# Two transformer layers: causal and ReLU-kernel attention with expert feed-forward stages

A Trainium2 kernel in raw Bass, and a series of changes to it. Each change is traced through the code, then its result is given.

The kernel runs the six entries of `STAGES` over eight chunks of 512 tokens, with PE, ACT, DVE, Pool and a DMA queue ordered by counted semaphores. In `attn0` each chunk has `NS0` = 20 fills, and three `pair` buffers of two PSUM banks each take turns holding scores by query and scores by key. DVE reduces the scores by query to row maxima eight fills ahead, and DMAs place the negated maxima in spare rows of `q_st`. The matmuls by key then yield shifted scores, ACT applies `Exp`, Pool zeroes future keys with `affine_select`, and PE accumulates the value products in `bank6`. A column of ones in `v_st` delivers the softmax denominator, which `take_half` inverts and multiplies in.

## The inputs

The reference program's inputs, by name, type and shape:

~~~text
L0_attn_x: float32 [8, 512, 128]
L0_attn_Wq: float32 [128, 128]
L0_attn_Wk: float32 [128, 128]
L0_attn_Wv: float32 [128, 128]
L0_attn_Wo: float32 [128, 128]
L0_attn_bo: float32 [128]
L0_ffn_Wr: float32 [128, 32]
L0_ffn_br: float32 [32]
L0_ffn_Wg_s: float32 [128, 64]
L0_ffn_bg_s: float32 [64]
L0_ffn_Wu_s: float32 [128, 64]
L0_ffn_bu_s: float32 [64]
L0_ffn_Wd_s: float32 [64, 128]
L0_ffn_bd_s: float32 [128]
L0_ffn_Wg: float32 [32, 128, 64]
L0_ffn_bg: float32 [32, 64]
L0_ffn_Wu: float32 [32, 128, 64]
L0_ffn_bu: float32 [32, 64]
L0_ffn_Wd: float32 [32, 64, 128]
L0_ffn_bd: float32 [32, 128]
L1_attn_w_qkv: float32 [128, 384]
L1_attn_w_out: float32 [128, 128]
L1_attn_b_out: float32 [128]
L1_attn_gamma: float32 [128]
L1_attn_beta: float32 [128]
L1_ffn_W1: float32 [8, 128, 512]
L1_ffn_b1: float32 [8, 512]
L1_ffn_W2: float32 [8, 512, 128]
L1_ffn_b2: float32 [8, 128]
L1_ffn_Wr: float32 [128, 8]
L1_ffn_br: float32 [8]
~~~

## The kernel

This version passes the check below. Parts that the changes do not touch are left out, as marked.

~~~python
from contextlib import ExitStack
import numpy as np
import concourse.bass as bass
from concourse import mybir
ALU = mybir.AluOpType
ACT = mybir.ActivationFunctionType
AX_X = mybir.AxisListType.X
F32 = mybir.dt.float32
F32R = mybir.dt.float32r
BF16 = mybir.dt.bfloat16
U32 = mybir.dt.uint32
P = 128
D = 128
NB, S = 8, 512
NT = S // P
H, HD = 16, 8
E0, K0, I0 = 32, 8, 64
NP = E0 // 2
NPS = NP + 1
E1, I1 = 8, 512
HC = I1 // P
NJ = E1 * HC
LN_EPS = 1e-5
KERN_EPS = 1e-6
SCALE = float(HD) ** -0.5
NPART = 3
GQ = D // HD
QK_ROWS = 6 * HD
# ... lines 29 to 32 left out
WO = 3
BG, BU, BDS, BR0, B1, B2, BR1 = 0, NPS, 2 * NPS, 2 * NPS + 1, 2 * NPS + 2, 2 * NPS + 2 + NJ, 2 * NPS + 2 + NJ + E1
NBIAS = BR1 + 1
C_ID, C_NEG, C_NEGT, C_SEL0, C_SEL1 = 0, P, 2 * P, 3 * P, 3 * P + NP * P
NCONST = C_SEL1 + E1 * P
C_OSEL = NCONST
NCONST_ALL = C_OSEL + 4 * (HD + 1)
STAGES = ("ffn0", "attn0", "ffn0", "ffn1", "attn1", "ffn1")
FIRST1 = 3
LAG = 3
NH0, NH1 = 5, 4
NHID = 3
NW1_LOADS = 4
LOAD1 = NW1 * P // (NW1_LOADS * NB)
VC = HD + 1
QUAD = 4
NQ = H // QUAD
NBLK = S // 32
ONE = 1
ROUND = 16
DOWNS = ("down0", "down1", "down2")
TAIL = {
# ... lines 55 to 68 left out
QKV_STEPS = (("pool", "keep"), ("pe", "q"), ("act", "q_hi"), ("dve", "q_lo"), ("pe", "k"), ("act", "k_hi"), ("dve", "k_lo"), ("pe", "v"), ("act", "v_out"))
NORM_STEPS = (("dve", "ln"), ("pool", "rstd"), ("dve", "xn"), ("pe", "turn"), ("act", "hi"), ("dve", "lo"))
ROUTE_STEPS = (("pe", "logits"), ("act", "lgT"), ("pe", "lg"), ("act", "aff"), ("dve", "top_a"), ("act", "exp"), ("dve", "top_b"), ("pe", "wT"), ("act", "wT_out"))
PREP = {
# ... lines 73 to 77 left out
QKV_AT = {
# ... lines 79 to 83 left out
FIRST_PUT = {"ffn0": 16, "ffn1": 25}
W1_AT = (10, 12, 14, 16)
PC = 32
NROW = 3
PRING = 3
NS1 = NQ * NT
NF = 5
NS0 = NQ * NF
AHEAD = 8
NPAIR = 3
HEAD_ORDER = (0, 2, 1, 3)
ACT_THIRD = (0, 2, 4, 6, 8, 10)
HALF_AT = {"attn0": 13, "attn1": 9}
PUT_AT = {"attn0": (11, 13, 18, 3), "attn1": (9, 10, 13, 1)}
Q_FILLS = ((0, ((3, 0),)), (1, ((3, 0),)), (0, ((2, 0), (0, 384))), (1, ((2, 0), (0, 384))), (None, ((1, 0),)))
K_FILLS = ((0, ((0, 0),)), (1, ((0, 0),)), (0, ((1, P), (3, 0))), (1, ((1, P), (3, 0))), (None, ((2, 0),)))
LOAD = 1024
class Steps:
    def __init__(self, sem, per):
        self.sem, self.per = sem, per
    def begin(self, visit):
        self.base, self.k = visit * self.per, 0
    def mark(self, ins):
        ins.then_inc(self.sem, 1)
        self.k += 1
        return self.base + self.k
    def end(self):
        assert self.k == self.per, (self.k, self.per)
SLOTS = {"ffn0": NPS, "attn0": NS0, "ffn1": NJ, "attn1": NS1}
BIAS_AT = 10
# ... lines 114 to 130 left out
def act_heads(n):
    return (0, 1, 3) if n in ACT_THIRD else (0, 1)
def build(nc, x_in, w0, w1, wa, biases, bd3, rows, consts, out, scratch, mixed):
    nc.disable_value_cache = True
    ctx = ExitStack()
    with ctx:
        def sb(name, shape, dt, stack=ctx):
            return stack.enter_context(nc.sbuf_tensor(name, shape, dt))
        def sem(name):
            return ctx.enter_context(nc.semaphore(name))
# ... lines 141 to 188 left out
        pair = [ctx.enter_context(nc.psum_tensor(f"pair{i}", [P, 2, S], F32)) for i in range(NPAIR)]
        bank6, bank7 = (ctx.enter_context(nc.psum_tensor(f"bank{i}", [P, S], F32)) for i in (6, 7))
# ... lines 191 to 240 left out
        class Chunk:
            def __init__(self, s, c):
                self.s, self.c, self.kind = s, c, STAGES[s]
                fixed = isinstance(c, int)
                self.first, self.last = fixed and c == 0, fixed and c == NB - 1
                self.very_first = self.first and s == 0
                self.causal = self.kind == "attn0"
                self.layer = 0 if self.causal else 1
                self.mem = {"attn0": mem0, "attn1": mem1}.get(self.kind)
                self.next_kind = STAGES[s + 1] if s + 1 < len(STAGES) else ""
                self.g_positive = not (self.first and STAGES[:s].count(self.kind) == 0)
            def stages_before(self, kind):
                return sum(a[:len(kind)] == kind for a in STAGES[:self.s])
            @property
            def G(self):
                return self.s * NB + self.c
            @property
            def g(self):
                return self.stages_before(self.kind) * NB + self.c
            @property
            def gf(self):
                return self.stages_before("ffn") * NB + (self.c if self.kind[:3] == "ffn" else 0)
            @property
            def ga(self):
                return self.stages_before("attn") * NB + self.c
            @property
            def parity(self):
                return self.c % 2
            @property
            def half(self):
                return 0 if self.kind[:4] == "attn" else self.parity
            def before(self):
                if self.first:
                    return Chunk(self.s - 1, NB - 1) if self.s else None
                return Chunk(self.s, self.c - 1)
            def after(self):
                if self.last:
                    return Chunk(self.s + 1, 0) if self.s + 1 < len(STAGES) else None
                return Chunk(self.s, self.c + 1)
        def settle(eng):
            if eng.engine not in passed:
                passed[eng.engine] = sem(f"passed{len(passed)}")
            eng.sem_inc(passed[eng.engine], 1)
        def products(eng, o, w_hi_, w_lo_, v_hi, v_lo, start=True, stop=True, **kw):
            eng.matmul(o, w_hi_, v_hi, start=start, stop=False, **kw)
            eng.matmul(o, w_hi_, v_lo, start=False, stop=False, **kw)
            return eng.matmul(o, w_lo_, v_hi, start=False, stop=stop, **kw)
        def reader(i, ring, n):
            if i >= ring:
                return i - ring + 1
            return max(r for r in range(n) if r % ring == i) + 1 - n
        def slot_steps(table, who, slot):
            return [step for at, engine, step in table if engine == who and at == slot]
        def prep_table(body_kind, kind):
            norm, route = PREP[body_kind]
            steps = [(at, *step) for at, step in zip(norm, NORM_STEPS)]
            if kind[:3] == "ffn":
                return steps + [(at, *step) for at, step in zip(route, ROUTE_STEPS)]
            put = [(FIRST_PUT[body_kind], "pool", "put")] if body_kind in FIRST_PUT else []
            steps += [(at, *step) for at, step in zip(QKV_AT[body_kind], QKV_STEPS) if step[1] != "keep" or kind == "attn1"]
            return put + steps
        def run(eng, who, prep, tail_, main, between=None):
# ... lines 303 to 327 left out
        def xs_of(ch):
            return x[:, bass.ds(ch.c * NT, NT), :]
        def tail_bank(ch):
            return bank[4] if ch.kind == "attn1" and not ch.last else bank7
        def row_of(i):
            return row[:, i, :].unsqueeze(1).broadcast_to([P, NT, D])
        def filled(ch, k):
            n, kind = k // 2, k % 2
            if kind:
                return p0_full, ch.g * NS0 + n + 1
            return s_used, ch.g * NS0 + n + AHEAD + 1
        def last_reader(ch, k):
            for b in range(k - 1, -1, -1):
                if b % NPAIR == k % NPAIR and (b % 2 or not ch.last or b // 2 + AHEAD < NS0):
                    return filled(ch, b)
            if ch.first:
                n = max(n for n in range(-AHEAD, 0) if 2 * n % NPAIR == k % NPAIR)
                return filled(ch, 2 * n)
            b = max(b for b in range(2 * NS0) if b % NPAIR == k % NPAIR)
            return filled(ch.before(), b)
        def pe_prep(eng, step, ch):
# ... lines 349 to 367 left out
            if step == "lg":
                eng.wait_ge(lgT_ready, ch.gf + 1)
                settle(eng)
                for t in range(NT):
                    ins = eng.transpose(bank7[:, t * ne:(t + 1) * ne], lgT[0:ne, t * P:(t + 1) * P], ident[0:ne, 0:ne])
# ... lines 373 to 393 left out
        def down0(eng, ch, p):
            eng.wait_ge(hi_ready, ch.g * NPS + p + 1)
            eng.wait_ge(lo_ready, ROUND + ch.g * NPS + p + 1)
            if p == 0 and ch.g_positive:
                eng.wait_ge(yT_ready, ch.g)
            products(eng, bank[5][:, :], w0_hi[:, DOWN0 + p, :], w0_lo[:, DOWN0 + p, :],
                     h_hi[:, p % NH0, :], h_lo[:, p % NH0, :], start=(p == 0), stop=False).then_inc(h_used, 1)
            if p == NPS - 1:
                for j in range(NPART):
                    ins = eng.matmul(bank[5][:, :], bd_parts[:, j, :], wT[:, ch.parity, :], start=False, stop=(j == NPART - 1))
                ins.then_inc(y_ps, 1)
# ... lines 405 to 417 left out
        def pv0(eng, ch, quad, part):
# ... lines 419 to 424 left out
            eng.wait_ge(p0_masked, ch.g * NS0 + quad * NF + (2, 4, 5)[part])
            for kb in ((0,), (1, 3), (2,))[part]:
                q0 = kb * P
                for j in range(QUAD):
                    fill = (j // 2, 2 + j // 2, 4)[part]
                    at = (0, P if kb == 1 else 0, 256 * (j // 2))[part]
                    ins = eng.matmul(bank6[PC * j:PC * (j + 1), q0:S], mem0.v_st[:, kb, quad, j, :],
                                     probs0[:, fill, j % 2, at:at + S - q0], start=(quad % 2 == 0 and kb == 0),
                                     stop=(quad % 2 == 1 and kb == 2), skip_group_check=True)
            ins.then_inc(pv0_done, 1)
        def pv1(eng, ch, n):
            quad, kb, i = n // NT, n % NT, ch.g * NS1 + n
            if kb == 0:
                eng.wait_ge(v_put, NQ * ch.ga + quad + 1)
            if kb == 0 and quad % 2 == 0:
                eng.wait_ge(o_turned, 2 * ch.ga - 1 + quad // 2)
            for j in range(QUAD):
                eng.wait_ge(p1_ready[j], ROUND + i + 1)
                ins = eng.matmul(bank[5 + quad // 2][PC * j:PC * (j + 1), :], mem1.v_st[:, kb, quad, j, :],
                                 probs[:, n % PRING, j, :], start=(n % 8 == 0), stop=(n % 8 == 7))
            ins.then_inc(pv1_done, 1)
# ... lines 446 to 490 left out
        def weight(eng, ch, p):
            if p == 0:
                eng.wait_ge(wT_ready, ch.gf + 1)
            eng.wait_ge(hid_ready, ROUND + ch.g * NPS + (p if p else -1))
            eng.matmul(bank[4][:, :], cbf[0:NPART * E0, C_SEL0 + p * P:C_SEL0 + (p + 1) * P], wT[:, ch.parity, :],
                       start=True, stop=True).then_inc(wb_ready, 1)
        def pe_ffn1(eng, ch, j):
            if j == 0 and ch.s == FIRST1 and ch.first:
                eng.wait_ge(w1_lo_done, ONE + NW1_LOADS * NB)
                eng.wait_ge(silu_ready, ROUND + ch.gf * NPS)
                eng.wait_ge(prod_ready, ROUND + ch.gf * NPS)
                eng.wait_ge(hid_ready, ROUND + ch.gf * NPS)
            eng.wait_ge(hid1_ready, ROUND + ch.g * NJ + reader(j, 3, NJ))
            products(eng, bank[j % 3][:, :], w1_hi[:, UP1 + j, :], w1_lo[:, UP1 + j, :],
                     xnT_hi[:, ch.half, :], xnT_lo[:, ch.half, :]).then_inc(u1_ready, 1)
            if j % HC == 1:
                e = j // HC
                if e == 0:
                    eng.wait_ge(wT_ready, ch.gf + 1)
                eng.wait_ge(rb_ready, ROUND + ch.g * E1 + e)
                eng.matmul(bank[4][:, :], cbf[0:NPART * E1, C_SEL1 + e * P:C_SEL1 + (e + 1) * P],
                           wT[0:NPART * E1, ch.parity, :], start=True, stop=True).then_inc(rb_ps, 1)
            if j >= LAG:
                down1(eng, ch, j - LAG)
        def heads_in(fill):
            which = Q_FILLS[fill][0]
            return ((0, 1), (2, 3)) if which is None else ((2 * which, 2 * which + 1),)
        def scores_by_query(eng, ch, f, b, heads):
            quad, fill = f // NF, f % NF
            if fill == 0:
                eng.wait_ge(st_in[quad], 32 * (ch.ga + 1))
            first_half = fill == NF - 1 and heads[0] == 0
            if fill == NF - 1 and not first_half:
                eng.wait_ge(s_half, NQ * ch.g + quad + 1)
            at0 = 256 * (heads[0] // 2) if fill == NF - 1 else 0
            for j in heads:
                rows_ = slice(PC * j, PC * j + NROW * HD)
                for i, (qt, at) in enumerate(Q_FILLS[fill][1]):
                    w, at = (qt + 1) * P, at + at0
                    eng.matmul(pair[b][:, j % 2, at:at + w], mem0.q_st[rows_, quad, qt * P:(qt + 1) * P],
                               mem0.k_st[rows_, quad, 0:w], start=(i == 0), stop=True, skip_group_check=True)
            for j in heads:
                at, n = ((384, 1), (384, 1), (256, 2), (256, 2), (at0 + 128, 1))[fill]
                ins = eng.matmul(pair[b][:, j % 2, at:at + n * P], identb, neg if n == 1 else neg.unsqueeze(1).broadcast_to([P, 2, P]),
                                 start=False, stop=True, skip_group_check=True)
            ins.then_inc(s_half if first_half else s_ready, 1)
        def scores_by_key(eng, ch, f, b, heads):
            quad, fill = f // NF, f % NF
            if fill == 0:
                eng.wait_ge(m_in[quad], 128 * (ch.g + 1))
            first_half = fill == NF - 1 and heads[0] == 0
            if fill == NF - 1 and not first_half:
                eng.wait_ge(st_half, NQ * ch.g + quad + 1)
            at0 = 256 * (heads[0] // 2) if fill == NF - 1 else 0
            for j in heads:
                rows_ = slice(PC * j, PC * j + NROW * HD + 2)
                for i, (kb, at) in enumerate(K_FILLS[fill][1]):
                    w, at = S - kb * P, at + at0
                    ins = eng.matmul(pair[b][:, j % 2, at:at + w], mem0.k_st[rows_, quad, kb * P:(kb + 1) * P],
                                     mem0.q_st[rows_, quad, kb * P:S], start=(i == 0), stop=True, skip_group_check=True)
            ins.then_inc(st_half if first_half else st_ready, 1)
        def pe_attn0(eng, ch, n):
            quad, fill = n // NF, n % NF
            if n == 0 and ch.first:
                eng.wait_ge(silu_ready, ROUND + ch.gf * NPS)
                eng.wait_ge(prod_ready, ROUND + ch.gf * NPS)
                eng.wait_ge(hid_ready, ROUND + ch.gf * NPS)
                eng.wait_ge(yT_ready, ch.gf)
                for f in range(AHEAD):
                    if f >= NPAIR:
                        eng.wait_ge(s_used, f - NPAIR + 1)
                    for heads in heads_in(f % NF):
                        scores_by_query(eng, ch, f, 2 * (f - AHEAD) % NPAIR, heads)
            f, owner, q_buf, k_buf = n + AHEAD, ch, 2 * n % NPAIR, (2 * n + 1) % NPAIR
            if f >= NS0:
                f, owner = f - NS0, None if ch.last else ch.after()
            q_heads, k_heads = heads_in(f % NF), heads_in(fill)
            if owner is not None:
                eng.wait_ge(*last_reader(ch, 2 * n))
                scores_by_query(eng, owner, f, q_buf, q_heads[0])
            if quad and fill < 2:
                pv0(eng, ch, quad - 1, 1 + fill)
            if n == NF - 1 and ch.first:
                eng.wait_ge(x_done, ONE + ch.s * NB)
            eng.wait_ge(*last_reader(ch, 2 * n + 1))
            scores_by_key(eng, ch, n, k_buf, k_heads[0])
            if fill == NF - 1:
                pv0(eng, ch, quad, 0)
            if owner is not None and len(q_heads) > 1:
                scores_by_query(eng, owner, f, q_buf, q_heads[1])
            if len(k_heads) > 1:
                scores_by_key(eng, ch, n, k_buf, k_heads[1])
        def pe_attn1(eng, ch, n):
            quad, kb, i = n // NT, n % NT, ch.g * NS1 + n
            if kb == 0:
                eng.wait_ge(st_in[quad], 32 * (ch.ga + 1))
            if n == 0 and ch.first:
                eng.wait_ge(ze_ready, ROUND + ch.stages_before("ffn1") * NB * E1)
            for j in HEAD_ORDER:
                rows_ = slice(PC * j, PC * j + NROW * HD)
                eng.wait_ge(p1_ready[j], ROUND + i)
                eng.matmul(bank[j][:, :], mem1.k_st[rows_, quad, kb * P:(kb + 1) * P], mem1.q_st[rows_, quad, :],
                           start=True, stop=True).then_inc(s1_ps, 1)
            if n:
                pv1(eng, ch, n - 1)
        def act_prep(eng, step, ch):
# ... lines 597 to 603 left out
            if step == "aff":
                eng.wait_ge(lg_ps, ch.gf + 1)
                src = bank7[:, 0:NT * ne].rearrange("p (t e) -> p t e", e=ne)
                eng.activation(aff[:, :, 0:ne], src, ACT.Sigmoid if ch.kind == "ffn0" else ACT.Copy).then_inc(aff_ready, 1)
            if step == "exp" and ch.kind == "ffn1":
                eng.wait_ge(mx_ready, ch.g + 1)
# ... lines 610 to 621 left out
        def act_tail(eng, step, ch):
            mem = ch.mem
            if step == "y_out":
                eng.wait_ge(y_ps, ch.g + 1)
                eng.activation(yT[:, :], bank[5][:, :], ACT.Identity, bias=bias[:, BDS:BDS + 1]).then_inc(yT_ready, 1)
            if step == "aT_hi":
                if ch.causal:
                    eng.wait_ge(mix_in, 16 * (ch.g + 1))
                else:
                    eng.wait_ge(aT_ready, ch.ga + 1)
                eng.activation(mem.aT_hi[:, :], (mixed_sb if ch.causal else mem.aT)[:, :], ACT.Copy).then_inc(aT_hi_ready, 1)
        def act_ffn0(eng, ch, p):
            def hi_part(q):
                eng.wait_ge(hid_ready, ROUND + ch.g * NPS + q + 1)
                eng.wait_ge(h_used, ROUND + ch.g * NPS + reader(q, NH0, NPS))
                eng.activation(h_hi[:, q % NH0, :], hid[:, q % NHID, :], ACT.Copy).then_inc(hi_ready, 1)
# ... lines 638 to 670 left out
        def act_attn0(eng, ch, n):
            quad, fill = n // NF, n % NF
            if n == 0 and ch.first:
                eng.wait_ge(x_done, ONE + ch.s * NB)
            if quad or not ch.first:
                eng.wait_ge(pv0_done, 3 * (NQ * ch.g + quad - 1) + 1 + fill // 2)
            eng.wait_ge(st_ready, ch.g * NS0 + n + 1)
            eng.activation(probs0[:, fill, :, :], pair[(2 * n + 1) % NPAIR][:, :, :], ACT.Exp).then_inc(p0_full, 1)
        def act_attn1(eng, ch, n):
            i = ch.g * NS1 + n
            if n == 0 and ch.first:
                eng.wait_ge(x_done, ONE + ch.s * NB)
            eng.wait_ge(pv1_done, ROUND + i - PRING + 1)
            for j in HEAD_ORDER:
                if j in act_heads(n):
                    eng.wait_ge(s1_ps, i * QUAD + HEAD_ORDER.index(j) + 1)
                    eng.activation(probs[:, n % PRING, j, :], bank[j][:, :], ACT.Relu).then_inc(p1_ready[j], 1)
        def dve_prep(eng, step, ch):
            if step == "ln":
# ... lines 690 to 695 left out
                eng.wait_ge(st.sem, v)
                settle(eng)
                for t in range(NT):
                    v = st.mark(eng.bn_aggr(mv[:, t, :], stats[:, t, :]))
# ... lines 700 to 734 left out
        def top0_a(eng, ch):
            st = top0
            st.begin(ch.g)
            eng.wait_ge(aff_ready, ch.gf + 1)
            settle(eng)
            for t in range(NT):
                v = st.mark(eng.max(m8[:, t, :], aff[:, t, :]))
            eng.wait_ge(st.sem, v)
            settle(eng)
            for t in range(NT):
                st.mark(eng.match_replace(sel[:, t, :], m8[:, t, :], aff[:, t, :], -1.0))
# ... lines 746 to 750 left out
        def top0_b(eng, ch):
            st = top0
            v = st.mark(eng.tensor_tensor(sel[:, :, :], sel[:, :, :], aff[:, :, :], ALU.not_equal))
            eng.wait_ge(st.sem, v)
            v = st.mark(eng.tensor_tensor(aff[:, :, :], aff[:, :, :], den[:, 1, :].unsqueeze(2).broadcast_to([P, NT, E0]), ALU.mult))
            eng.wait_ge(st.sem, v)
            v = st.mark(eng.tensor_tensor(wgt[:, :, :], aff[:, :, :], sel[:, :, :], ALU.mult))
            eng.wait_ge(st.sem, v)
            weight_parts(eng, st, E0)
            st.end()
        def weight_parts(eng, st, ne):
            v = st.mark(eng.tensor_copy(wparts[:, :, 0:ne], wgt[:, :, 0:ne]))
            eng.wait_ge(st.sem, v)
            v = st.mark(eng.tensor_tensor(sel[:, :, 0:ne], wgt[:, :, 0:ne], wparts[:, :, 0:ne], ALU.subtract))
            eng.wait_ge(st.sem, v)
            v = st.mark(eng.tensor_copy(wparts[:, :, ne:2 * ne], sel[:, :, 0:ne]))
            eng.wait_ge(st.sem, v)
            st.mark(eng.tensor_tensor(wparts[:, :, 2 * ne:3 * ne], sel[:, :, 0:ne], wparts[:, :, ne:2 * ne], ALU.subtract))
        def over_experts(ap):
            return ap.broadcast_to([P, NT, E1])
        def top1_a(eng, ch):
# ... lines 772 to 774 left out
            eng.wait_ge(aff_ready, ch.gf + 1)
            settle(eng)
            for t in range(NT):
                v = st.mark(eng.max(m8[:, t, :], aff[:, t, 0:E1]))
            eng.wait_ge(st.sem, v)
            settle(eng)
            for t in range(NT):
                v = st.mark(eng.max_index(i8[:, t, :], m8[:, t, :], aff[:, t, 0:E1]))
# ... lines 783 to 808 left out
        def combine(eng, ch, e):
# ... lines 810 to 815 left out
            if e == 0:
                eng.wait_ge(y_tok, ch.gf)
            settle(eng)
            eng.scalar_tensor_tensor(dst, ybank[:, :], bias[:, B2 + e:B2 + e + 1], rb[:, e % 2, :],
                                     ALU.add, ALU.mult).then_inc(ze_ready, 1)
# ... lines 821 to 825 left out
        def dve_ffn0(eng, ch, p):
# ... lines 827 to 833 left out
            eng.wait_ge(hid_ready, ROUND + ch.g * NPS + reader(p, 2, NPS))
            settle(eng)
            eng.scalar_tensor_tensor(prod[:, p % 2, :], bank[2 + p % 2][:, :], bias[:, BU + p:BU + p + 1],
                                     gate[:, p % 2, :], ALU.add, ALU.mult).then_inc(prod_ready, 1)
# ... lines 838 to 857 left out
        def take_half(eng, ch, half):
            mem, n = ch.mem, 2 * ch.ga + half
            if ch.causal:
                eng.wait_ge(pv0_done, 3 * (NQ * ch.g + 2 * half + 2))
                src = bank6
            else:
                eng.wait_ge(pv1_done, ROUND + ch.g * NS1 + (2 * half + 2) * NT)
                src = bank[5 + half]
            eng.wait_ge(attn_ready, n)
            eng.transpose(mem.o_turn[:, :, :].rearrange("p n c -> p (n c)"), src[:, :]).then_inc(o_turned, 1)
            eng.wait_ge(o_turned, n + 1)
            o = mem.o_turn[:, :, 0:2 * VC].rearrange("p n (g c) -> p n g c", c=VC)
            if ch.causal:
                eng.reciprocal(rden[:, 1, :, :], o[:, :, :, HD]).then_inc(rden_ready, 1)
            else:
                eng.tensor_scalar(rden[:, 0, :, :], o[:, :, :, HD], KERN_EPS, None, ALU.add).then_inc(eps_added, 1)
                eng.wait_ge(eps_added, 2 * ch.g + half + 1)
                eng.reciprocal(rden[:, 1, :, :], rden[:, 0, :, :]).then_inc(rden_ready, 1)
            eng.wait_ge(rden_ready, n + 1)
            if half == 0:
                eng.wait_ge(aT_ready, ch.ga)
            eng.tensor_tensor(
                mem.attn[:, :, 16 * half:16 * half + 16].rearrange("p n (g d) -> p n g d", d=HD), o[:, :, :, 0:HD],
                rden[:, 1, :, :].unsqueeze(3).broadcast_to([P, NBLK, 2, HD]), ALU.mult).then_inc(attn_ready, 1)
        def finish(eng, ch):
            mem = ch.mem
            eng.wait_ge(attn_ready, 2 * ch.ga + 2)
            if ch.causal:
                eng.wait_ge(perm_out, 64 * ch.g)
                dst = mem.aT[:, :].rearrange("p (q n b) -> p n b q", q=GQ, b=2)
            else:
                eng.wait_ge(aT_lo_ready, ch.ga)
                dst = mem.aT[:, :]
            eng.transpose(dst, mem.attn[:, :, :].rearrange("p n c -> p (n c)")).then_inc(aT_ready, 1)
        def maximum(eng, ch, f, b):
            quad, fill, m = f // NF, f % NF, mem0
            k = ch.g * NS0 + f + 1
            q = m.rmax[:, quad % 2, :, :]
            src = pair[b]
            eng.wait_ge(s_ready, k)
            heads = slice(0, QUAD) if fill == NF - 1 else slice(2 * Q_FILLS[fill][0], 2 * Q_FILLS[fill][0] + 2)
            if fill == NF - 1:
                eng.tensor_reduce(q[:, 1, :].rearrange("p (h b) -> p b h", b=2), src[:, :, :].rearrange("p b (h s) -> p b h s", h=2),
                                  AX_X, ALU.max).then_inc(s_used, 1)
            elif len(Q_FILLS[fill][1]) == 1:
                eng.tensor_reduce(q[:, 3, heads], src[:, :, :], AX_X, ALU.max).then_inc(s_used, 1)
            else:
                eng.tensor_reduce(q[:, 2, heads], src[:, :, 0:384], AX_X, ALU.max)
                eng.tensor_reduce(q[:, 0, heads], src[:, :, 384:S], AX_X, ALU.max).then_inc(s_used, 1)
            if fill == NF - 1:
                st = neg_max
                st.begin(NQ * ch.g + quad)
                eng.wait_ge(s_used, k)
                if quad:
                    eng.wait_ge(m_in[quad - 1], 128 * (ch.g + 1))
                else:
                    eng.wait_ge(m_in[NQ - 1], 128 * ch.g)
                v = st.mark(eng.tensor_scalar(m.mx[:, :, 0:QUAD], q, -1.0, None, ALU.mult))
                eng.wait_ge(st.sem, v)
                v = st.mark(eng.scalar_tensor_tensor(m.mx[:, :, QUAD:2 * QUAD], q, -1.0, m.mx[:, :, 0:QUAD].bitcast(F32), ALU.mult, ALU.subtract))
                eng.wait_ge(st.sem, v)
                st.mark(eng.transpose(m.mxT[:, :, :].rearrange("p n c -> p (n c)"), m.mx[:, :, :].rearrange("p n c -> p (n c)").bitcast(F32)))
                st.end()
        def dve_attn0(eng, ch, n):
            if n == 0 and ch.first:
                for f in range(AHEAD):
                    maximum(eng, ch, f, 2 * (f - AHEAD) % NPAIR)
            f = n + AHEAD
            if f < NS0:
                maximum(eng, ch, f, 2 * n % NPAIR)
            elif not ch.last:
                maximum(eng, ch.after(), f - NS0, 2 * n % NPAIR)
            if n == HALF_AT["attn0"]:
                take_half(eng, ch, 0)
        def dve_attn1(eng, ch, n):
            i = ch.g * NS1 + n
            if n == HALF_AT["attn1"]:
                take_half(eng, ch, 0)
            eng.wait_ge(pv1_done, ROUND + i - PRING + 1)
            for j in HEAD_ORDER:
                if j not in act_heads(n):
                    eng.wait_ge(s1_ps, i * QUAD + HEAD_ORDER.index(j) + 1)
                    eng.tensor_scalar(probs[:, n % PRING, j, :], bank[j][:, :], 0.0, None, ALU.max).then_inc(p1_ready[j], 1)
        def dve_tail(eng, step, ch):
            if step == "combine":
                combine(eng, ch, E1 - 1)
            if step == "x_up":
                eng.wait_ge(y_tok, ch.gf + 1)
                settle(eng)
                eng.scalar_tensor_tensor(xs_of(ch), bank6[:, :].rearrange("p (t d) -> p t d", d=D), 0.5, xs_of(ch),
                                         ALU.mult, ALU.add).then_inc(x_done, 1)
# ... lines 949 to 961 left out
            if step == "y_norm":
# ... lines 963 to 971 left out
                eng.wait_ge(st.sem, v)
                settle(eng)
                for t in range(NT):
                    v = st.mark(eng.bn_aggr(y_mv[:, t, :], y_stats[:, t, :]))
# ... lines 976 to 996 left out
        def pool_tail(eng, step, ch):
            if step == "y_rstd":
                eng.wait_ge(y_var, ch.g + 1)
                eng.tensor_tensor(y_rstd[:, :], y_ve[:, :], mhalf[:, :], ALU.pow).then_inc(y_rstd_ready, 1)
            if step == "y_add":
                eng.wait_ge(tail.sem, 13 * ch.g + 13)
                xk = mem1.xk[:, ch.parity, :, :]
                eng.tensor_tensor(xk, xk, row_of(2), ALU.mult).then_inc(y_scaled, 1)
                eng.wait_ge(y_scaled, ch.g + 1)
                eng.wait_ge(x_biased, ch.ga + 1)
                eng.tensor_tensor(xs_of(ch), xs_of(ch), xk, ALU.add).then_inc(x_done, 1)
        def put_values(eng, ch, quad):
# ... lines 1009 to 1017 left out
            elif not ch.first:
                eng.wait_ge(pv1_done, ROUND + (ch.g - 1) * NS1 + (quad + 1) * NT)
            settle(eng)
            at = VC * (quad % 2)
            eng.tensor_copy(ch.mem.v_st[:, :, quad, :, at:at + HD], ch.mem.v_tok[:, :, quad, :, :]).then_inc(v_put, 1)
        def pool_attn(eng, ch, slot):
            if slot == BIAS_AT:
# ... lines 1025 to 1033 left out
        def mask(eng, ch, n):
            fill = n % NF
            eng.wait_ge(p0_full, ch.g * NS0 + n + 1)
            settle(eng)
            if fill < NF - 1:
                tile = probs0[:, fill, :, 0:P if fill < 2 else 2 * P]
            else:
                tile = probs0[:, fill, :, :].rearrange("p b (k s) -> p (b k) s", s=2 * P)[:, :, 0:P]
            eng.affine_select(tile, tile, pattern=[[0, 2 if fill < 2 else 4], [1, P]], compare_op=ALU.is_ge, fill=0.0,
                              base=0, channel_multiplier=-1).then_inc(p0_masked, 1)
# ... lines 1044 to 1048 left out
                                  ALU.subtract).then_inc(lo_ready, 1)
            elif ch.kind == "ffn1":
                j = slot
                if j % 2 == 0:
                    eng.wait_ge(hi1a_ready, ch.g * (NJ // 2) + j // 2 + 1)
                    eng.tensor_tensor(h_lo[:, j % NH1, :], hid[:, j % NHID, :], h_hi[:, j % NH1, :].bitcast(F32),
                                      ALU.subtract).then_inc(lo1p_ready, 1)
            else:
                pool_attn(eng, ch, slot)
        def write_stacks(eng, ch):
            eng.wait_ge(st_in[NQ - 1], 32 * ch.ga)
            for i in range(2):
                for part in range(2):
                    eng.wait_ge(lo_cut if part else hi_cut, 2 * ch.ga + i + 1)
                    rows_ = [r for r in range(NROW) if (r == (1 if i == 0 else 2)) == (part == 1)]
                    for r in rows_:
                        eng.dma_start(stacks[i, :, r * HD:(r + 1) * HD, :],
                                      ch.mem.parts[:, i, part, :].bitcast(F32)).then_inc(scr_w, 16)
        def read_stacks(eng, ch, g):
            if g == 0:
                eng.wait_ge(scr_w, 32 + (ch.ga + 1) * 2 * NROW * 16)
            if not ch.first and ch.causal:
                eng.wait_ge(st_ready, (ch.g - 1) * NS0 + (g + 1) * NF)
            elif not ch.first:
                eng.wait_ge(s1_ps, ((ch.g - 1) * NS1 + (g + 1) * NT) * QUAD)
            for i, st in enumerate((ch.mem.q_st, ch.mem.k_st)):
                src = stacks[i, g * QUAD:(g + 1) * QUAD, :, :].rearrange("h r s -> (h r) s")
                eng.dma_start(st[:, g, :].bitcast(F32), src).then_inc(st_in[g], 16)
        def mix_heads(eng, ch):
            eng.wait_ge(aT_ready, ch.ga + 1)
            settle(eng)
            heads = mixed[bass.ds(ch.ga, 1), :, :].rearrange("g (a j d) s -> g j a d s", j=QUAD, d=HD)[0]
            for j in range(QUAD):
                eng.dma_start(heads[j], ch.mem.aT[PC * j:PC * (j + 1), :]).then_inc(perm_out, 16)
            eng.wait_ge(perm_out, 64 * (ch.ga + 1))
            settle(eng)
            eng.wait_ge(aT_lo_ready, ch.ga)
            settle(eng)
            eng.dma_start(mixed_sb[:, :].rearrange("p (h r) -> p h r", h=H),
                          mixed[bass.ds(ch.ga, 1), :, :].rearrange("g (h d) (q r) -> g (d q) h r", d=HD, q=GQ)[0]).then_inc(mix_in, 16)
        def max_rows(eng, ch, quad):
            eng.wait_ge(neg_max.sem, 3 * (NQ * ch.g + quad + 1))
            for i in range(2):
                for b in range(4):
                    dst = mem0.q_st[NROW * HD + i:P:PC, quad, :].rearrange("h (t b s) -> h t b s", b=4, s=PC)[:, :, b, :]
                    at = PC * b + QUAD * i
                    eng.dma_start(dst.bitcast(F32), mem0.mxT[at:at + QUAD, :, :]).then_inc(m_in[quad], 16)
        def dma_body(eng, s, c):
            ch = Chunk(s, c)
            before, after = ch.before(), ch.after()
            if s == FIRST1 - 1:
                if ch.first:
                    mix_heads(eng, before)
                    eng.wait_ge(x_done, ONE + s * NB)
                for i in range(NW1_LOADS):
                    eng.wait_ge(w1_lo_done, ONE + NW1_LOADS * ch.c + i)
                    eng.dma_start(stage_w1[:, :], w1[:, bass.ds((NW1_LOADS * ch.c + i) * LOAD1, LOAD1)]).then_inc(w1_in, 16)
            if ch.kind == "attn0":
                if ch.first:
                    max_rows(eng, ch, 0)
                max_rows(eng, ch, 1)
                if not ch.last:
                    write_stacks(eng, after)
                max_rows(eng, ch, 2)
                if not ch.last:
                    read_stacks(eng, after, 0)
                if before.kind == "attn0":
                    mix_heads(eng, before)
# ... lines 1117 to 1129 left out
        def _(eng):
# ... lines 1131 to 1135 left out
            eng.wait_ge(zeroed, 2)
            for i, src in enumerate((mixed_sb, mem0.aT)):
                eng.dma_start(stacks[i, :, NROW * HD:PC, :], src[:, :]).then_inc(scr_w, 16)
            for n, (src, _, _, cols) in enumerate(loads):
                if n >= 4:
                    eng.wait_ge(w_lo_done, n - 3)
                if n < len(loads) - 1:
                    eng.dma_start(stage_w[:, n % 4, 0:cols], src).then_inc(w_in[n % 4], 16)
                else:
                    eng.dma_start(stage_w[:, n % 4, 0:cols - P], src[:, 0:cols - P]).then_inc(w_in[n % 4], 16)
                    by_strip = src[:, cols - P:cols].rearrange("(g j d) n -> j g d n", j=QUAD, d=HD)
                    for j in range(QUAD):
                        eng.dma_start(stage_w[PC * j:PC * (j + 1), n % 4, cols - P:cols], by_strip[j]).then_inc(w_in[n % 4], 16)
# ... lines 1149 to 1159 left out
        def _(eng):
            for counts in (lo_ready, lo1p_ready):
                eng.sem_inc(counts, ROUND)
            eng.memset(mhalf[:, :], -0.5).then_inc(pool_init, 1)
            eng.memset(mixed_sb[:, :], 0.0).then_inc(zeroed, 1)
            eng.memset(mem0.aT[:, :], 1.0).then_inc(zeroed, 1)
            eng.wait_ge(pool_init, 1)
            run(eng, "pool", pool_prep, pool_tail, pool_main)
        @block.scalar
        def _(eng):
# ... lines 1170 to 1173 left out
            eng.activation(cbf[:, :], stage_c[:, 0:NCONST], ACT.Copy).then_inc(const_ready, 1)
            for n, (_, hi, _, cols) in enumerate(loads):
                eng.wait_ge(w_in[n % 4], 16 * (n // 4 + 1) + (16 * QUAD if n == len(loads) - 1 else 0))
                eng.activation(hi, stage_w[:, n % 4, 0:cols], ACT.Copy).then_inc(w_hi_done, 1)
            eng.wait_ge(w_lo_done, len(loads))
            def main(eng, ch, slot):
                if ch.kind == "ffn0":
                    act_ffn0(eng, ch, slot)
                elif ch.kind == "ffn1":
                    act_ffn1(eng, ch, slot)
                elif ch.kind == "attn1":
                    act_attn1(eng, ch, slot)
                else:
                    act_attn0(eng, ch, slot)
            run(eng, "act", act_prep, act_tail, main)
        @block.vector
        def _(eng):
# ... lines 1191 to 1197 left out
            for j in range(NPART):
                src = stage_bd[:, 0, :] if j == 0 else stage_bd[:, 1, :]
                v = bd_steps.mark(eng.tensor_copy(bd_parts[:, j, :], src))
                eng.wait_ge(bd_steps.sem, v)
                if j < NPART - 1:
                    v = bd_steps.mark(eng.tensor_tensor(stage_bd[:, 1, :], src, bd_parts[:, j, :], ALU.subtract))
                    eng.wait_ge(bd_steps.sem, v)
            bd_steps.end()
            for e in range(E1):
                eng.memset(iota8[:, :, e], float(e)).then_inc(const_ready, 1)
            for n, (_, hi, lo, cols) in enumerate(loads):
                eng.wait_ge(w_hi_done, n + 1)
                eng.tensor_tensor(lo, stage_w[:, n % 4, 0:cols], hi.bitcast(F32), ALU.subtract).then_inc(w_lo_done, 1)
            eng.wait_ge(x_in_sem, 16)
            eng.wait_ge(w_lo_done, len(loads))
            def ones(s):
# ... lines 1214 to 1221 left out
                if s + 1 < len(STAGES) and STAGES[s + 1] == "attn0":
                    st = init0
                    st.begin(0)
                    st.mark(eng.memset(mem0.mx[:, :, :].bitcast(F32), 0.0))
                    v = st.mark(eng.memset(mem0.v_st[:, :, :, :, :], 0.0))
                    eng.wait_ge(st.sem, v)
                    values_ones(st, mem0)
                    st.end()
            def values_ones(st, mem):
                for half in range(2):
                    at = VC * half + HD
                    st.mark(eng.memset(mem.v_st[:, :, half:NQ:2, :, at:at + 1], 1.0))
            def main(eng, ch, slot):
                if ch.kind == "ffn0":
                    dve_ffn0(eng, ch, slot)
                elif ch.kind == "ffn1":
                    dve_ffn1(eng, ch, slot)
                elif ch.kind == "attn1":
                    dve_attn1(eng, ch, slot)
                else:
                    dve_attn0(eng, ch, slot)
# ... lines 1243 to 1251 left out
            def main(eng, ch, slot):
                if ch.kind == "ffn0":
                    pe_ffn0(eng, ch, slot)
                elif ch.kind == "ffn1":
                    pe_ffn1(eng, ch, slot)
                elif ch.kind == "attn1":
                    pe_attn1(eng, ch, slot)
                else:
                    pe_attn0(eng, ch, slot)
            run(eng, "pe", pe_prep, pe_tail, main)
def _layout(i):
# ... lines 1263 to 1277 left out
    bd3 = np.tile(f["L0_ffn_bd"], (NPART, 1))
    rows = np.tile(np.stack([f["L0_attn_bo"], f["L1_attn_b_out"], f["L1_attn_gamma"], f["L1_attn_beta"]])[None], (P, 1, 1))
# ... lines 1280 to 1287 left out
    for part in range(NPART):
        for e in range(E0):
            at = C_SEL0 + e * I0
            consts[part * E0 + e, at:at + I0] = 1
        for e in range(E1):
            consts[part * E1 + e, C_SEL1 + e * P:C_SEL1 + (e + 1) * P] = 1
    x = f["L0_attn_x"].reshape(NB * NT, P, D).transpose(1, 0, 2)
    return dict(x=x, w0=w0, w1=w1, wa=wa, biases=biases, bd3=bd3, rows=rows, consts=consts)
def kernel(**inputs):
# ... lines 1297 to 1300 left out
    for name, a in _layout(inputs).items():
        a = np.ascontiguousarray(a)
        arrays[f"in_{name}_dram"] = a
        args.append(nc.dram_tensor(f"in_{name}_dram", a.shape, mybir.dt.from_np(a.dtype), kind="ExternalInput").ap())
    out = nc.dram_tensor("out_0_dram", (P, NB * NT, D), F32, kind="ExternalOutput").ap()
    scratch = nc.dram_tensor("parts_dram", (2 * NB, 2, H, QK_ROWS, S), BF16, kind="Internal").ap()
    mixed = nc.dram_tensor("mixed_dram", (NB, P, S), F32, kind="Internal").ap()
# ... lines 1308 to 1312 left out
~~~

## The check

Each version is built for the chip and then run in the instruction-level simulator with its race detector on. The run must end, and the outputs must be finite and agree with the reference within bounds. A version can fail by a data race (a PSUM bank conflict among them), a semaphore race, a deadlock, NaN or inf, wrong values, a read of memory that it has not written, or a refusal by the build. The simulator fills memory that was never written with NaN and refuses most reads of bytes that still belong to an earlier tile.

## Change 1, to the kernel above

~~~diff
--- before.py
+++ after.py
@@ -893,7 +893,7 @@
             quad, fill, m = f // NF, f % NF, mem0
             k = ch.g * NS0 + f + 1
             q = m.rmax[:, quad % 2, :, :]
-            src = pair[b]
+            src = pair[2 * (f - AHEAD) % NPAIR]
             eng.wait_ge(s_ready, k)
             heads = slice(0, QUAD) if fill == NF - 1 else slice(2 * Q_FILLS[fill][0], 2 * Q_FILLS[fill][0] + 2)
             if fill == NF - 1:
~~~

`maximum` now computes the `pair` buffer it reduces from its own fill number `f`, as `2 * (f - AHEAD) % NPAIR`, instead of taking the argument `b`. Two things are to be checked: whether that index equals the `q_buf` that `pe_attn0` fills when `dve_attn0` passes `f - NS0` for the next chunk, and whether it equals `b` for the fills with `f < NS0`.

From n = 12 on, `dve_attn0` calls `maximum` for the next chunk with `f - NS0` = n - 12 and `b` = 2n % 3. The new index is 2(n - 20) % 3. As 40 leaves 1 modulo 3, the two differ at every such slot. At n = 12 of the first chunk, PE fills `q_buf` = 24 % 3 = 0, but f = 0 gives -16 % 3 = 2. For f < `NS0`, `f - AHEAD` is n, so the index equals `b`, and the prologue passes the same expression. Those fills are unchanged.

At n = 12 DVE waits for `s_ready` >= 21 and reduces `pair[2]`. PE posts that count with its last `neg` matmul into `pair[0]` and moves on. `scores_by_key` there needs only `s_used` >= 20, from DVE's slot 11. At n = 13 `q_buf` is 2, and `last_reader(ch, 26)` returns `p0_full` >= 12, an ACT count. PE then writes scores and `neg` into `pair[2]`. Its wait for `s_used` >= 21 comes later, before `pair[0]` is refilled. Nothing orders these PE writes and DVE's read of the same bank and partitions.

Verdict: it fails with a data race.

Result: the version failed with a data race.

~~~text
PsumBankConflict: PSUM bank conflict (core 0): DVE READ(pair2) and the earlier PE WRITE(pair2) both use PSUM bank 4, partitions 0-31, and nothing orders them: the earlier instruction is PE instruction #1763 and engine DVE is only synchronized with PE instructions through #1756. Two engines may not access one 2048-byte PSUM bank within the same 32-partition quadrant at the same time, reads included and whether or not their bytes overlap (here partitions 0-127 on PE and 0-127 on DVE): the bank is one single-ported RAM per partition and the hardware does not arbitrate. On trn2 the NEFF runs to completion and NRT reports TRAINIUM_NC_ERROR_TYPE_PSUM_COLLISION (NRT_EXEC_COMPLETED_WITH_ERR, code 1004), a colliding read can return corrupted data and a colliding Activation or DVE write is mostly dropped; measured for every pairing of a PE write, an Activation read or write and a DVE read or write in one block, clean across quadrants and across banks. Order the two with a semaphore wait, or put them on different banks. (neuron-cc's scheduler fences such pairs, in a pass concourse does not run; Tile serializes the accesses to each PSUM bank.)
[cut]
~~~

## Change 2, to the kernel above

~~~diff
--- before.py
+++ after.py
@@ -525,10 +525,10 @@
             at0 = 256 * (heads[0] // 2) if fill == NF - 1 else 0
             for j in heads:
                 rows_ = slice(PC * j, PC * j + NROW * HD)
-                for i, (qt, at) in enumerate(Q_FILLS[fill][1]):
+                for qt, at in Q_FILLS[fill][1]:
                     w, at = (qt + 1) * P, at + at0
                     eng.matmul(pair[b][:, j % 2, at:at + w], mem0.q_st[rows_, quad, qt * P:(qt + 1) * P],
-                               mem0.k_st[rows_, quad, 0:w], start=(i == 0), stop=True, skip_group_check=True)
+                               mem0.k_st[rows_, quad, 0:w], start=True, stop=True, skip_group_check=True)
             for j in heads:
                 at, n = ((384, 1), (384, 1), (256, 2), (256, 2), (at0 + 128, 1))[fill]
                 ins = eng.matmul(pair[b][:, j % 2, at:at + n * P], identb, neg if n == 1 else neg.unsqueeze(1).broadcast_to([P, 2, P]),
@@ -544,10 +544,10 @@
             at0 = 256 * (heads[0] // 2) if fill == NF - 1 else 0
             for j in heads:
                 rows_ = slice(PC * j, PC * j + NROW * HD + 2)
-                for i, (kb, at) in enumerate(K_FILLS[fill][1]):
+                for kb, at in K_FILLS[fill][1]:
                     w, at = S - kb * P, at + at0
                     ins = eng.matmul(pair[b][:, j % 2, at:at + w], mem0.k_st[rows_, quad, kb * P:(kb + 1) * P],
-                                     mem0.q_st[rows_, quad, kb * P:S], start=(i == 0), stop=True, skip_group_check=True)
+                                     mem0.q_st[rows_, quad, kb * P:S], start=True, stop=True, skip_group_check=True)
             ins.then_inc(st_half if first_half else st_ready, 1)
         def pe_attn0(eng, ch, n):
             quad, fill = n // NF, n % NF
~~~

Every score matmul in `scores_by_query` and `scores_by_key` now carries `start=True`, where only the first block of each fill did. Two things are to be checked: whether the `neg` matmul with `start=False` still adds to the scores of both query blocks in `pair[b]`, and whether both key blocks of a bank keep their scores until the `Exp` in `act_attn0` reads them.

In fills 2 and 3 `scores_by_query` puts query tile 2 at columns 0:384 and tile 0 at 384:512 of one bank. The Trainium skill, page "PSUM — Partial Sum Buffer", states that a starting matmul clears the written-bits of its whole bank, not the data. The second start leaves 0:384 clear, so `neg` over 256:512 adds at 384:512 and overwrites tile 2's diagonal scores at 256:384.

Those scores feed only `maximum`. Tile 2's maximum still covers 256 real scores, and it serves as a per-query shift: `m.mx` goes to `q_st` rows 24 and 25, which meet rows of ones in `k_st`. The probabilities come from `scores_by_key`. The shift scales numerator and the ones column `HD` alike, and `reciprocal` cancels it, provided that `Exp` does not overflow and the sum does not vanish. That rests on scores of moderate size, since the scores at 256:384 no longer bound the shift.

By key, block 1 fills 128:512 and block 3 then fills 0:128. The second start clears bits at 128:512 but keeps the scores. No `start=False` matmul follows in that bank before `Exp`, which `st_ready` releases after both.

Verdict: it passes the check.

Result: the version passed the check.

## Change 3, on top of change 2

~~~diff
--- before.py
+++ after.py
@@ -544,10 +544,10 @@
             at0 = 256 * (heads[0] // 2) if fill == NF - 1 else 0
             for j in heads:
                 rows_ = slice(PC * j, PC * j + NROW * HD + 2)
-                for kb, at in K_FILLS[fill][1]:
+                for i, (kb, at) in enumerate(K_FILLS[fill][1]):
                     w, at = S - kb * P, at + at0
                     ins = eng.matmul(pair[b][:, j % 2, at:at + w], mem0.k_st[rows_, quad, kb * P:(kb + 1) * P],
-                                     mem0.q_st[rows_, quad, kb * P:S], start=True, stop=True, skip_group_check=True)
+                                     mem0.q_st[rows_, quad, kb * P:S], start=(i == 0), stop=True, skip_group_check=True)
             ins.then_inc(st_half if first_half else st_ready, 1)
         def pe_attn0(eng, ch, n):
             quad, fill = n // NF, n % NF
~~~

`scores_by_key` goes back to `start=(i == 0)`, while every score matmul in `scores_by_query` keeps `start=True`. Two things are to be checked: whether a second key block written with `start=False` overwrites its columns of `pair[b]` rather than adding to old data, and whether the `neg` matmul finds the written-bits set on all query score columns it must add to.

For fills 2 and 3 `K_FILLS` puts key block 1 at columns 128:512 and block 3 at 0:128. Block 1 has `start=True` and 128 output partitions, so it clears the written-bits of all 512 columns in all four quadrants and sets those of 128:512. Block 3 with `start=False` finds 0:128 clear. By the Trainium skill, page "PSUM — Partial Sum Buffer", a clear bit means overwrite, so no old data enters.

By query, tile 2 takes 0:384 and tile 0 takes 384:512, both with `start=True`. After the second, only 384:512 is set. `neg` spans 256:512, so it adds for tile 0 but replaces tile 2's scores at 256:384. The loss reaches only `q[:, 2, heads]`, a maximum that still includes keys 0:256. Its negative is added to every key's score of that query through `q_st` rows 24 and 25. `affine_select` masks future keys separately. The same factor therefore stands in the value sums and in the denominator `o[:, :, :, HD]`, and the division removes it, as long as scores of moderate size keep `Exp` finite and the denominator above zero.

Verdict: it passes the check.

Result: the version passed the check.

## Change 4, on top of change 2

~~~diff
--- before.py
+++ after.py
@@ -525,10 +525,10 @@
             at0 = 256 * (heads[0] // 2) if fill == NF - 1 else 0
             for j in heads:
                 rows_ = slice(PC * j, PC * j + NROW * HD)
-                for qt, at in Q_FILLS[fill][1]:
+                for i, (qt, at) in enumerate(Q_FILLS[fill][1]):
                     w, at = (qt + 1) * P, at + at0
                     eng.matmul(pair[b][:, j % 2, at:at + w], mem0.q_st[rows_, quad, qt * P:(qt + 1) * P],
-                               mem0.k_st[rows_, quad, 0:w], start=True, stop=True, skip_group_check=True)
+                               mem0.k_st[rows_, quad, 0:w], start=(i == 0), stop=True, skip_group_check=True)
             for j in heads:
                 at, n = ((384, 1), (384, 1), (256, 2), (256, 2), (at0 + 128, 1))[fill]
                 ins = eng.matmul(pair[b][:, j % 2, at:at + n * P], identb, neg if n == 1 else neg.unsqueeze(1).broadcast_to([P, 2, P]),
~~~

`scores_by_query` goes back to `start=(i == 0)`, while every score matmul in `scores_by_key` keeps `start=True`. Two things are to be checked: whether no matmul accumulates onto an earlier key block of `pair[b]` after a later `start=True` in its bank, and whether the `neg` matmul adds to the scores of both query blocks in the two-block fills.

In fills 2 and 3 `scores_by_key` writes block 1 to columns 128:512 and block 3 to 0:128 of the bank of head `j % 2`. The second `start=True` clears the bank's written-bits, but the scores at 128:512 remain as data. In fill 4 heads 0 and 1 take 0:256, and heads 2 and 3 take 256:512, each with one starting matmul. The `neg` matmuls of slot n go to `q_buf` = 2n % 3, never to that slot's `k_buf` = (2n + 1) % 3, and a later slot refills that buffer only after the wait from `last_reader`. So no matmul adds to an earlier key block, and `Exp`, released by `st_ready` after the last one, reads all 512 columns intact.

In the two-block query fills the first matmul has `start=True`. It clears the bank's bits and sets those of 0:384. The second, with `start=False`, finds 384:512 clear, overwrites them and sets their bits. All bits under the `neg` matmul at 256:512 are then set, so it adds to keys 256:384 of tile 2 and to keys 0:128 of tile 0. Both reductions in `maximum` see masked scores.

Verdict: it passes the check.

Result: the version passed the check.

## Change 5, to the kernel above

~~~diff
--- before.py
+++ after.py
@@ -1076,14 +1076,11 @@
                 eng.dma_start(st[:, g, :].bitcast(F32), src).then_inc(st_in[g], 16)
         def mix_heads(eng, ch):
             eng.wait_ge(aT_ready, ch.ga + 1)
-            settle(eng)
             heads = mixed[bass.ds(ch.ga, 1), :, :].rearrange("g (a j d) s -> g j a d s", j=QUAD, d=HD)[0]
             for j in range(QUAD):
                 eng.dma_start(heads[j], ch.mem.aT[PC * j:PC * (j + 1), :]).then_inc(perm_out, 16)
             eng.wait_ge(perm_out, 64 * (ch.ga + 1))
-            settle(eng)
             eng.wait_ge(aT_lo_ready, ch.ga)
-            settle(eng)
             eng.dma_start(mixed_sb[:, :].rearrange("p (h r) -> p h r", h=H),
                           mixed[bass.ds(ch.ga, 1), :, :].rearrange("g (h d) (q r) -> g (d q) h r", d=HD, q=GQ)[0]).then_inc(mix_in, 16)
         def max_rows(eng, ch, quad):
~~~

The three `settle(eng)` calls in `mix_heads` are removed, and its waits and DMAs stay in their order. Two things are to be checked: whether the wait on `aT_ready` alone orders the DMAs that read `mem.aT` after the transpose in `finish`, and whether the adjacent waits on `perm_out` and `aT_lo_ready` both hold back the DMA from `mixed` into `mixed_sb`.

`finish` ends with a transpose into `mem.aT` that carries `.then_inc(aT_ready, 1)`, so the count rises when the data is written. `mix_heads` waits for `ch.ga + 1` before its four DMAs. The Trainium skill, page "DMA: Bandwidth & Descriptors", states that a semaphore wait happens on the issuing sequencer before dispatch. The wait therefore holds back every DMA behind it. `settle` creates a semaphore in `passed` at an engine's first call and raises it, and no printed line waits on it.

Each of the four DMAs adds 16 to `perm_out`, 64 per chunk, and the wait for `64 * (ch.ga + 1)` asks for the total of all issued so far. It passes only when every one has landed in `mixed`. The next wait, on `aT_lo_ready`, is a separate `wait_ge` of the same queue, and the DMA into `mixed_sb` starts only after both, as in `read_stacks`, where two waits already stand before a DMA with no `settle`. The later orders also stand: `finish` waits for `64 * ch.g` before it rewrites `mem.aT`, and `aT_hi` waits for `mix_in`. Every read keeps the wait that orders it.

Verdict: it passes the check.

Result: the version passed the check.
